# A change to a kernel

A Trainium2 kernel in raw Bass. Each change is traced through the code before it is run; then its result is given, and at the end why.

## The inputs

The reference program's inputs, by name, type and shape:

~~~text
L0_attn_x: float32 [4, 1024, 128]
L0_attn_w_q: float32 [128, 1024]
L0_attn_w_k: float32 [128, 1024]
L0_attn_w_v: float32 [128, 1024]
L0_attn_w_proj: float32 [1024, 128]
L0_attn_b_proj: float32 [128]
L0_attn_ln_gamma: float32 [128]
L0_attn_ln_beta: float32 [128]
L0_ffn_gate_w: float32 [32, 128]
L0_ffn_gate_bias: float32 [32]
L0_ffn_w_gate: float32 [32, 64, 128]
L0_ffn_w_up: float32 [32, 64, 128]
L0_ffn_w_down: float32 [32, 128, 64]
L0_ffn_sh_gate: float32 [128, 128]
L0_ffn_sh_up: float32 [128, 128]
L0_ffn_sh_down: float32 [128, 128]
L1_attn_W_qkv: float32 [128, 384]
L1_attn_b_qkv: float32 [384]
L1_attn_W_out: float32 [128, 128]
L1_attn_b_out: float32 [128]
L1_ffn_Wg: float32 [128, 8]
L1_ffn_bg: float32 [8]
L1_ffn_W1: float32 [8, 128, 512]
L1_ffn_b1: float32 [8, 512]
L1_ffn_W2: float32 [8, 512, 128]
L1_ffn_b2: float32 [8, 128]
L1_ffn_gamma: float32 [128]
L1_ffn_beta: float32 [128]
L2_attn_A_real: float32 [128]
L2_attn_A_imag: float32 [128]
L2_attn_B_real: float32 [128]
L2_attn_B_imag: float32 [128]
L2_attn_C_real: float32 [128]
L2_attn_C_imag: float32 [128]
L2_attn_D: float32 [128]
L2_ffn_w_router: float32 [128, 8]
L2_ffn_b_router: float32 [8]
L2_ffn_w1: float32 [8, 128, 512]
L2_ffn_b1: float32 [8, 512]
L2_ffn_w2: float32 [8, 512, 128]
L2_ffn_b2: float32 [8, 128]
L3_attn_Wq: float32 [128, 256]
L3_attn_bq: float32 [256]
L3_attn_Wk: float32 [128, 256]
L3_attn_bk: float32 [256]
L3_attn_Wv: float32 [128, 256]
L3_attn_bv: float32 [256]
L3_attn_Wg: float32 [128, 256]
L3_attn_bg: float32 [256]
L3_attn_Wo: float32 [256, 128]
L3_attn_bo: float32 [128]
L3_ffn_index_b: int32 [256]
L3_ffn_index_t: int32 [256]
L3_ffn_sw1: float32 [64, 128]
L3_ffn_sb1: float32 [64]
L3_ffn_sw2: float32 [64, 128]
L3_ffn_sb2: float32 [64]
L3_ffn_sw3: float32 [128, 64]
L3_ffn_sb3: float32 [128]
L3_ffn_s_ln_g: float32 [64]
L3_ffn_s_ln_b: float32 [64]
L3_ffn_sg_w: float32 [1, 128]
L3_ffn_sg_b: float32 [1]
L3_ffn_eg_w: float32 [8, 128]
L3_ffn_eg_b: float32 [8]
L3_ffn_exp_bias: float32 [8]
L3_ffn_ew1: float32 [8, 64, 128]
L3_ffn_eb1: float32 [8, 64]
L3_ffn_ew2: float32 [8, 64, 128]
L3_ffn_eb2: float32 [8, 64]
L3_ffn_ew3: float32 [8, 128, 64]
L3_ffn_eb3: float32 [8, 128]
L3_ffn_sel_ln_g: float32 [64]
L3_ffn_sel_ln_b: float32 [64]
~~~

## The kernel

This version passes the check below. Parts that the changes do not touch are left out, as marked.

~~~python
import concourse.bass as bass
from concourse import mybir
from contextlib import ExitStack
F32 = mybir.dt.float32
F16 = mybir.dt.float16
BF16 = mybir.dt.bfloat16
I32 = mybir.dt.int32
U32 = mybir.dt.uint32
ALU = mybir.AluOpType
ACT = mybir.ActivationFunctionType
AX = mybir.AxisListType
P = 128
D = 128
BATCH, SEQ = 4, 1024
TOK = BATCH * SEQ
NT = TOK // P
CH = 512
NCH = TOK // CH
TPC = CH // P
DMA = 16
# ... lines 21 to 23 left out
class Stage:
    def __init__(self, nc, name):
        self.nc, self.name, self.stack, self.sems = nc, name, ExitStack(), []
# ... lines 27 to 33 left out
    def sb(self, name, shape, dt=F32):
        return self.stack.enter_context(self.nc.sbuf_tensor(f"{self.name}_{name}", shape, dt))
    def ps(self, name, shape, dt=F32):
        return self.stack.enter_context(self.nc.psum_tensor(f"{self.name}_{name}", shape, dt))
    def sem(self, name):
        self.sems.append(self.nc.alloc_semaphore(f"{self.name}_{name}"))
        return self.sems[-1]
    def block(self):
        return self.stack.enter_context(self.nc.Block())
class Chain:
    def __init__(self, eng, sem):
        self.eng, self.sem, self.n = eng, sem, 0
    def __call__(self, ins, base=0):
        self.n += 1
        ins.then_inc(self.sem, 1)
        self.eng.wait_ge(self.sem, base + self.n)
def rows(dram):
    return dram.rearrange("(t p) d -> p t d", p=P)
def over(ap, shape):
    return ap.to_broadcast(shape)
def make_identity(nc, ident):
    with Stage(nc, "ident") as st:
        cleared, made = st.sem("cleared"), st.sem("made")
        block = st.block()
        @block.gpsimd
        def _(pool):
            nc.gpsimd.memset(ident[:], 0.0).then_inc(cleared, 1)
            pool.wait_ge(cleared, 1)
# ... lines 62 to 123 stand in the diff
    KT = SEQ // P
    NC = SEQ // CH
    UPC = KT
    U = UPC * NC
    STEPS = U // 2
    NI = BATCH * groups
    NPROB = 8
    LEAD = U - 12
    PER_HALF = U // NC
    X_SCALE, W_SCALE = 2.0 ** 4, 2.0 ** 6
    MADE = 1.0 / (X_SCALE * W_SCALE)
    SCALE = {"q": HD ** -0.5 * MADE, "k": MADE, "v": MADE}
    PARTS = ((0, 0), (0, 1), (1, 0))
    PIECES = (("k", 0), ("k", 1), ("q", 0), ("q", 1), ("v", 0), ("v", 1))
    WHICH = {"q": 0, "k": 1, "v": 2}
# ... lines 139 to 147 left out
    with Stage(nc, "attn0") as st:
        x_all = [st.sb(f"x_all{n}", [P, TOK], F16) for n in range(2)]
        xb, w = ([st.sb(f"{n}{part}", [P, 2] + shape, F16) for part in range(2)] for n, shape in (("xb", [SEQ]), ("w", [3, P])))
        hi, lo = st.sb("hi", [P, 2, 2, SEQ], F16), st.sb("lo", [P, 2, 2, SEQ], F16)
# ... lines 152 to 154 left out
        shift, sel = st.sb("shift", [P, 2, SEQ], BF16), st.sb("sel", [P, P], BF16)
        half_max, ones = st.sb("half_max", [P, heads, KT, 2]), st.sb("ones", [P, 32])
# ... lines 157 to 159 left out
        w_in = prob[:].rearrange("p n h q -> p (n h q)")[:, 0:3 * SEQ].rearrange("p (n e) -> p n e", n=3)
        w_all = [esum[:].rearrange("p s c h q -> p (s c h q)")[:, part * 2 * SEQ:(part + 1) * 2 * SEQ].bitcast(F16)[:, 0:3 * SEQ]
                 .rearrange("p (n e) -> p n e", n=3) for part in range(2)]
        score = st.ps("score", [P, 2, heads, CH])
# ... lines 164 to 177 stand in the diff
        def iterations(eng, body):
            body(0, 0, True, False)
            with eng.Fori(0, (NI - 2) // 2) as j:
                body(2 * j + 1, 1, False, False)
                body(2 * j + 2, 0, False, False)
            body(NI - 1, 1, False, True)
# ... lines 184 to 189 stand in the diff
            c, j = divmod(u - NPROB, UPC)
            return 2 * ADDS * i + ADDS * c + max(j, 1)
        @block.sync
        def _(sp):
            def load_in(i, slot, split_w):
                b, g = i // groups % BATCH, i % groups
                for part in range(2):
                    sp.dma_start(xb[part][:, slot, :], x_all[part][:, bass.ds(b * SEQ, SEQ)]).then_inc(in_loaded[slot], DMA)
                    sp.dma_start(w[part][:, slot, :, :], split_w[part][:, :, bass.ds(g * P, P)]).then_inc(in_loaded[slot], DMA)
            def factors(i, slot):
                sp.wait_ge(sums_read, i + 1)
                for j in range(NC * heads):
                    sp.dma_start(sums_d[slot, j:j + 1, :], sums[j * 32:j * 32 + 1, :]).then_inc(sums_out, DMA)
# ... lines 203 to 210 left out
            def lower(i, slot, c):
# ... lines 212 to 216 left out
                for h in range(heads):
                    sp.dma_start(shift[h * HD:h * HD + 1, slot, c * CH:(c + 1) * CH],
                                 max_d[slot, c].rearrange("(h a t) q -> h a (t q)", h=heads, a=1)[h]).then_inc(shift_in[slot], DMA)
# ... lines 220 to 224 left out
            def body(i, slot, first, final):
                if not final:
                    sp.wait_ge(made, len(PIECES) * (i + 1))
                    load_in(i + 2, slot, w_d)
                lower(i, slot, 1)
                if not first:
                    factors(i - 1, 1 - slot)
                if not final:
# ... lines 233 to 256 stand in the diff
            nc.gpsimd.memset(sel[:], 1.0).then_inc(consts, 1)
            nc.gpsimd.memset(nmax[:], 0.0).then_inc(consts, 1)
            nc.gpsimd.memset(shift[:], 0.0).then_inc(consts, 1)
            def body(i, slot, first, final):
                for c in range(NC):
                    own = esum[:, slot, c, :, :]
                    for j in range(1, UPC):
                        u = c * UPC + j
                        pool.wait_ge(exped, U * i + u + 1)
# ... lines 266 to 273 stand in the diff
                        else:
                            pool.wait_ge(added, ADDS * (NC * i + c) + j - 1)
                            before = own
                        nc.gpsimd.tensor_tensor(own, before, prob[:, u % NPROB, :, :], ALU.add).then_inc(added, 1)
                        if (c, j) in OUT_PARTS and not first:
                            normalise(i - 1, 1 - slot, OUT_PARTS[c, j])
            def normalise(i, slot, part):
                if part == 0:
                    pool.wait_ge(inv_back, DMA * heads * (i + 1))
                    pool.wait_ge(read_out, NC * (i + 1))
                width = NC * CH // len(OUT_PARTS)
                c, q = divmod(part * width, CH)
                own = out[:, slot, c, q:q + width]
                nc.gpsimd.tensor_tensor(own, own, invB[:, c, q:q + width], ALU.mult).then_inc(normed, 1)
            iterations(pool, body)
            for part in range(len(OUT_PARTS)):
                normalise(NI - 1, 1, part)
        @block.tensor
        def _(pe):
            mm = nc.tensor.matmul
# ... lines 294 to 300 stand in the diff
                for n, (ks, qs) in enumerate(((hi, hi), (hi, lo), (lo, hi), (None, None))):
                    if ks is None and t == 0:
                        pe.wait_ge(shift_in[slot], DMA * heads * (NC * (i // 2) + c + 1))
                    for h in range(heads):
                        r = rows_of(h)
                        if ks is None:
                            last = mm(score[:, u % 2, h, :], sel[r, :], shift[r, slot, queries], start=False, stop=True)
                        else:
                            last = mm(score[:, u % 2, h, :], ks[r, slot, WHICH["k"], keys], qs[r, slot, WHICH["q"], queries],
                                      start=(n == 0), stop=False)
                last.then_inc(scored, 1)
            def look(i, slot, m, first):
                t, half = divmod(m, 2)
                if m == 0:
# ... lines 315 to 342 stand in the diff
                c, t = divmod(u, UPC)
                pe.wait_ge(exped, U * i + u + 1)
                if u == 0:
                    pe.wait_ge(v_ready, 2 * (i + 1))
# ... lines 347 to 358 left out
            def body(i, slot, first, final):
# ... lines 360 to 363 left out
                for s in range(STEPS):
# ... lines 365 to 372 left out
                    if s in BEFORE and not final:
# ... lines 374 to 378 left out
                        elif n == 5:
                            pe.wait_ge(v_ready, 2 * (i + 1) + 1)
                        else:
                            pe.wait_ge(lo_ready, 4 * (i + 1) + n)
# ... lines 383 to 385 left out
                    if s == K1_STEP and not final:
                        pe.wait_ge(lo_ready, 4 * (i + 1) + 1)
                        project(i + 1, 1 - slot, 1)
                    elif s == SUM_STEP and not first:
                        if final:
                            pe.wait_ge(v_ready, 2 * (i + 1))
# ... lines 392 to 404 stand in the diff
            iterations(pe, body)
            pe.wait_ge(sums_read, NI - 1)
            total(NI - 1, 1)
        @block.scalar
        def _(act):
            def exp(i, u, first):
                act.wait_ge(scored, U * i + u + 1)
                if not (first and u < NPROB):
# ... lines 413 to 426 stand in the diff
                if c == 0 and any_before:
                    act.wait_ge(out_stored, DMA * (i - 1))
                nc.scalar.activation(out[:, slot, c, :], acc[:], ACT.Copy).then_inc(read_out, 1)
            def read_sums(i, any_before):
# ... lines 431 to 433 left out
                nc.scalar.activation(sums[:], small[:], ACT.Copy).then_inc(sums_read, 1)
            def body(i, slot, first, final):
                for s in range(STEPS):
# ... lines 437 to 441 left out
                    if s == K1_STEP + 1 and not final:
                        take(i + 1, 1 - slot, 1)
                    elif s == SUM_STEP + 1 and not first:
                        read_sums(i - 1, True)
                    exp(i, u + 1, first)
                    if s in BEFORE and not final:
# ... lines 448 to 459 stand in the diff
            iterations(act, body)
            read(NI - 1, 1, 1, False)
            read_sums(NI - 1, True)
# ... lines 463 to 472 stand in the diff
                V.tensor_reduce(nmax[:, c, 0:heads * TPC].rearrange("p (h t) -> p h t", h=heads), half_max[:, :, tiles, :], AX.X, ALU.min
                                ).then_inc(merged, 1)
            def turn(i, c, any_before):
                dve.wait_ge(merged, NC * i + c + 1)
# ... lines 477 to 487 stand in the diff
                V.reciprocal(flat[:], flat[:]).then_inc(inverted, 1)
            def body(i, slot, first, final):
                def beside(u):
                    n, _, m = item_of(i, slot, u)
                    if not (final and u >= LEAD):
# ... lines 493 to 502 left out
                for s in range(STEPS):
# ... lines 504 to 506 left out
                    if s == K1_STEP + 1 and not final:
                        take_low(i + 1, 1 - slot, 1)
                    beside(u + 1)
                    then(u + 1)
                    if BEFORE.get(s, 4) < 4 and not final:
# ... lines 512 to 530 stand in the diff
    HEADS, R = 16, 8
    HG = 4
    PAIR = 2
    NP = HG // PAIR
    COL = P // HG
    NG = HEADS // HG
# ... lines 537 to 539 left out
    NI = BATCH * NG
    KT = SEQ // P
    NQ = SEQ // CH
    STEPS = NQ * KT
    U = STEPS * NP
    TILES = U * PAIR
    NPROB = 4 * HG
    RING = 3
    NPEEK = 2
    LEAD = 9
    HALF_ITEMS = U // NQ
# ... lines 551 to 556 left out
    with Stage(nc, "attn1") as st:
# ... lines 558 to 560 left out
        half_max = st.sb("half_max", [P, 2, HG, KT])
# ... lines 562 to 564 left out
        peek = st.ps("peek", [P, NPEEK, PAIR, CH])
        score = st.ps("score", [P, RING, CH])
        acc = st.ps("acc", [P, CH])
        loaded, v_loaded, shift_in = ([st.sem(f"{n}{s}") for s in range(2)] for n in ("loaded", "v_loaded", "shift_in"))
        shift_out, cleared, ones_made = st.sem("shift_out"), st.sem("cleared"), st.sem("ones_made")
        stored = [st.sem(f"stored{half}") for half in range(NQ)]
        peeked, maxed, merged, max_ready, scored, exped, weighed, read_out = (
            st.sem(n) for n in ("peeked", "maxed", "merged", "max_ready", "scored", "exped", "weighed", "read_out"))
        block = st.block()
# ... lines 574 to 738 left out
            def maximum(i, m):
                c, pair, t, half = m // HALF_ITEMS, m // KT % NP, m // HALF_ITEMS * TPC + m % KT // 2, m % 2
                dve.wait_ge(peeked, U * i + m + 1)
                V.tensor_reduce(half_max[:, half, PAIR * pair:PAIR * (pair + 1), t], peek[:, m % NPEEK, :, :], AX.X, ALU.max, negate=True
                                ).then_inc(maxed, 1)
# ... lines 744 to 774 left out
def output_projection(nc, name, o_d, sums_d, scale, w, bias, residual, s, beside=None):
# ... lines 776 to 782 left out
        acc = st.ps("acc", [P, 2, TPC, D])
        job = beside(st) if beside else None
        consts, inverted, divided = (st.sem(n) for n in ("consts", "inverted", "divided"))
        o_loaded = [st.sem(f"o_loaded{n}") for n in range(2)]
        projected, summed, biased = st.sem("projected"), st.sem("summed"), st.sem("biased")
        block = st.block()
# ... lines 789 to 795 left out
        def _(pool):
            if job:
                job.run(pool, nc)
# ... lines 799 to 804 left out
            def load(i, slot, first):
                if not first:
                    sp.wait_ge(projected, i - 1)
                sp.dma_start(o[:, slot, :, :], o_d.rearrange("(k p) t -> p k t", p=P)[:, :, bass.ds(i * CH, CH)]
                             ).then_inc(o_loaded[slot], DMA)
                if sums_d is not None:
                    sp.dma_start(sums[:, slot, :, :], sums_d.rearrange("(k p) t -> p k t", p=P)[:, :, bass.ds(i * CH, CH)]
                                 ).then_inc(o_loaded[slot], DMA)
# ... lines 813 to 854 left out
def project_and_route_stage(nc, ident, o_d, w, bias, s, xnT, router, router_bias, cT_d, beside, gated):
    KH = o_d.shape[0] // P
    E = 32
    PARTS = 3
# ... lines 859 to 864 left out
        score, pick, tmp = (st.sb(n, [P, NT, E]) for n in ("score", "pick", "masked"))
        parts = st.sb("parts", [P, NT, PARTS, E], BF16)
# ... lines 867 to 870 left out
        before = st.sb("before", [P, 8, 8])
# ... lines 872 to 874 left out
        acc = st.ps("acc", [P, 2, TPC, D])
# ... lines 876 to 879 left out
        consts, projected, biased, summed = (st.sem(n) for n in ("consts", "projected", "biased", "summed"))
        o_loaded = [st.sem(f"o_loaded{n}") for n in range(2)]
        names = ("router_in", "made", "table_stored", "w_turned", "w_ready", "logits", "route_step", "scored", "parts_ready", "b_turned", "b_copied")
        (router_in, made, stored, w_turned, w_ready, logits, route_step, scored, parts_ready, b_turned, b_copied) = (st.sem(n) for n in names)
        gated_in = st.sem("gated_in")
        block = st.block()
# ... lines 886 to 905 left out
        def _(pool):
            nc.gpsimd.memset(before[:], 1.0).then_inc(made, 1)
            nc.gpsimd.tensor_copy(ident16[:], ident[:]).then_inc(made, 1)
            pool.wait_ge(made, 2)
            nc.gpsimd.affine_select(out=before[:], in_=before[:], compare_op=ALU.is_ge, fill=0.0, base=-1,
                                    pattern=[[1, 8], [-1, 8]], channel_multiplier=0).then_inc(made, 1)
            job.square(pool, nc)
# ... lines 913 to 942 left out
        def _(act):
            job.root(act, nc)
            act.wait_ge(logits, 1)
            nc.scalar.activation(score[:], lg[:], ACT.Sigmoid).then_inc(scored, 1)
# ... lines 947 to 1044 left out
def combine_stage(nc, name, ident, x, s, s_norm, f_d, f_turned, f_norm, x_out, xn_d, xnT):
    NG = 4
    GT = NT // NG
    wide = [P, GT, D]
    norm = s_norm or f_norm
# ... lines 1050 to 1055 left out
        stats, moments = st.sb("stats", [P, 2, GT, 6]), st.sb("moments", [P, 2, GT, 2])
        var, std, rstd, shift = (st.sb(n, [P, 2, GT]) for n in ("var", "std", "rstd", "shift"))
        gamma, beta = (st.sb(n, [P, D]) for n in ("gamma", "beta")) if norm else (None, None)
        ftp = st.ps("ftp", [P, 2, GT, D]) if f_turned else None
        tp = st.ps("tp", [P, 2, GT * P])
        consts, dve_step, f_tp = st.sem("consts"), st.sem("dve_step"), st.sem("f_tp")
        loaded = [st.sem(f"loaded{g}") for g in range(NG)]
        var_in, std_in, factors_in, normed_in, ready_in = (st.sem(f"{n}_in") for n in ("var", "std", "factors", "normed", "ready"))
        var_x, std_x, factors_x, xn_ready = (st.sem(n) for n in ("var_x", "std_x", "factors_x", "xn_ready"))
        summed, gated, x_ready = (st.sem(n) for n in ("summed", "gated", "x_ready"))
        turned, evacuated, stored = (st.sem(n) for n in ("turned", "evacuated", "stored"))
        block = st.block()
# ... lines 1068 to 1090 left out
            def statistics(n, src, eps, ready):
                for t in range(GT):
                    last = V.bn_stats(stats[:, n, t, :], src[:, t, :])
                link(last)
                for t in range(GT):
                    last = V.bn_aggr(moments[:, n, t, :], stats[:, n, t, :])
                link(last)
                V.tensor_scalar(var[:, n, :].unsqueeze(2), moments[:, n, :, 1:2], eps, None, ALU.add).then_inc(ready, 1)
# ... lines 1099 to 1211 left out
            def evacuate(g):
                act.wait_ge(turned, g + 1)
                nc.scalar.activation(xnT[:, g * GT * P:(g + 1) * GT * P], tp[:, g % 2, :], ACT.Copy).then_inc(evacuated, 1)
# ... lines 1215 to 1232 left out
    def __init__(self, ctx, nc, weights):
        self.HT = 17
        self.weights = weights
        self.raw = ctx.enter_context(nc.sbuf_tensor("gated_raw", [P, 3, self.HT, P], F32))
    def load(self, sp, loaded):
        w_gate, w_up, w_down, sh_gate, sh_up, sh_down = self.weights
        for n, (src, sh) in enumerate(((w_gate, sh_gate), (w_up, sh_up), (w_down, sh_down))):
# ... lines 1240 to 1268 left out
        acc = st.ps("acc", [P, CH])
        c_loaded, made, acted, tmp_ready, mixed, h_high, h_split, summed, copied = (
            st.sem(n) for n in ("c_loaded", "made", "acted", "tmp_ready", "mixed", "h_high", "h_split", "summed", "copied"))
        first_up, second_up, w_turned, w_high, w_split, x_high, x_split = (
            st.sem(n) for n in ("first_up", "second_up", "w_turned", "w_high", "w_split", "x_high", "x_split"))
        block = st.block()
# ... lines 1275 to 1289 left out
        def _(sp):
            sp.dma_start(cT[:], cT_d[:, :]).then_inc(c_loaded, DMA)
# ... lines 1292 to 1365 left out
            def high(i, slot, k, any_before):
                s = (slot * HT + k) % 2
                act.wait_ge(mixed, i * HT + k + 1)
                if any_before:
                    act.wait_ge(summed, i * HT + k - 1)
                nc.scalar.activation(h_parts[0][:, s, :], h[:, s, :], ACT.Copy).then_inc(h_high, 1)
# ... lines 1372 to 1436 left out
    def __init__(self, ctx, nc, name, weights_d):
        self.weights_d = weights_d
        E, _, F = weights_d[0].shape
        self.w2 = ctx.enter_context(nc.sbuf_tensor(f"{name}_w2", [P, E * F], F32))
    def load(self, sp, loaded):
        w2_d = self.weights_d[2]
        sp.dma_start(self.w2[:].rearrange("p (k d) -> p k d", d=D), w2_d.rearrange("e (k p) d -> p (e k) d", p=P)).then_inc(loaded, DMA)
# ... lines 1444 to 1449 left out
    def __init__(self, st, held, send_d, share_d, xs_d, weights, blank_d=None):
        self.held, self.send_d, self.share_d, self.xs_d, self.weights, self.blank_d = held, send_d, share_d, xs_d, weights, blank_d
        self.share = st.sb("share", [P, 2, NT])
        self.send = st.sb("send", [P, 2, NT], I32)
        self.rows = st.sb("sent_rows", [P, NT, ROW])
        self.loaded, self.sent, self.weights_in = st.sem("send_loaded"), st.sem("sent"), st.sem("weights_in")
# ... lines 1456 to 1459 left out
    def load(self, sp):
        sp.dma_start(self.send[:], self.send_d[:]).then_inc(self.loaded, DMA)
        sp.dma_start(self.share[:], self.share_d[:]).then_inc(self.loaded, DMA)
# ... lines 1463 to 1497 left out
        self.nc, self.o_d, self.sums_d, self.inv_d, self.scale, self.w, self.bias, self.s = nc, o_d, sums_d, inv_d, scale, w, bias, s
# ... lines 1499 to 1502 left out
        self.w_in, self.sums_in, self.inv_out, self.o_in, self.inverted, self.scaled, self.divided, self.projected, self.summed = (
            st.sem(n) for n in ("w_in", "sums_in", "inv_out", "o_in", "inverted", "scaled", "divided", "proj_done", "proj_summed"))
# ... lines 1505 to 1507 left out
    def tiles(self, r):
        return range(r * self.AT, (r + 1) * self.AT)
    def load(self, sp):
        sp.dma_start(self.sums[:], self.pieces(self.sums_d)).then_inc(self.sums_in, DMA)
        sp.dma_start(self.wt[:], self.w).then_inc(self.w_in, DMA)
        sp.dma_start(self.bias_b[:], broadcast_rows(self.bias)).then_inc(self.w_in, DMA)
        sp.dma_start(self.o[:], self.o_d[:]).then_inc(self.o_in, DMA)
# ... lines 1515 to 1521 left out
    def invert(self, dve):
        V = self.nc.vector
        dve.wait_ge(self.sums_in, DMA)
        V.reciprocal(self.sums[:], self.sums[:]).then_inc(self.inverted, 1)
        dve.wait_ge(self.w_in, 2 * DMA)
        V.tensor_scalar(self.wt[:], self.wt[:], self.scale, None, ALU.mult).then_inc(self.scaled, 1)
# ... lines 1528 to 1530 left out
        own = slice(i * CH, (i + 1) * CH)
# ... lines 1532 to 1541 left out
    def take(self, dve, bank, r):
        dve.wait_ge(self.projected, r + 1)
        own = self.tiles(r)
        self.nc.vector.tensor_tensor(self.s[:, own[0]:own[-1] + 1, :], bank[:].rearrange("p (t d) -> p t d", d=D),
                                     self.bias_b[:].unsqueeze(1).to_broadcast([P, len(own), D]), ALU.add).then_inc(self.summed, 1)
def sorted_experts_stage(nc, name, ident, blocks, xs_d, expert_d, weights, y_d, beside=None):
# ... lines 1548 to 1568 left out
        (consts, x_turned, x_copied, projected, gelu_done, summed, b2_ready, y_ready, b1_turned, b1_ready) = (st.sem(n) for n in names)
        stored, kept = st.sem("stored"), st.sem("kept")
        loaded, w1_in = ([st.sem(f"{n}{u}") for u in range(UNROLL)] for n in ("loaded", "w1_in"))
        job = beside(st) if beside else None
        block = st.block()
# ... lines 1574 to 1744 left out
    HEADS, HD, GROUP = 16, 8, 4
# ... lines 1746 to 1753 left out
        part = [st.sb(f"part{n}", [P, 2, TOK], BF16) for n in range(3)]
# ... lines 1755 to 1759 left out
        score, shifted, mask, hot, weight, rank, place, place2 = (
            st.sb(n, full) for n in ("score", "shifted", "mask", "hot", "weight", "rank", "place", "place2"))
        pair, pair2 = st.sb("pair", four), st.sb("pair2", four)
        before = st.sb("before", [P, E, E])
# ... lines 1764 to 1768 left out
        slot, wsel = st.sb("slot", [P, 2, NT]), st.sb("wsel", [P, 2, NT])
        send_i = st.sb("send_i", [P, 2, NT], I32)
        first_i, first = st.sb("first_i", [P, blocks], I32), st.sb("first", [P, blocks])
        past, owner, owner_i = st.sb("past", [1, blocks, E]), st.sb("owner", [1, blocks]), st.sb("owner_i", [1, blocks], I32)
        ps = st.ps("ps", [P, SLOTS, CH])
# ... lines 1774 to 1776 left out
        w_in, consts, filled, high, rested, middle, low, v_ready, stored = (st.sem(n) for n in names)
# ... lines 1778 to 1781 left out
        block = st.block()
# ... lines 1783 to 2018 left out
        self.turns, self.turn_tmp = st.sb("turns", [P, 3, self.LOG]), st.sb("turn_tmp", [P, 3])
        self.kept = st.sb("kept", [P, self.KEPT, SEQ])
        self.tmp, self.tmp2 = st.sb("tmp", [P, SEQ]), st.sb("tmp2", [P, SEQ])
        self.par_in, self.step, self.squared, self.rooted, self.finished, self.stored = (
            st.sem(n) for n in ("par_in", "step", "squared", "rooted", "finished", "stored"))
        self.based, self.turn_step, self.turned, self.doubled = (st.sem(n) for n in ("based", "turn_step", "turned", "doubled"))
    def load(self, sp):
        for n, vec in enumerate(self.vecs):
            sp.dma_start(self.par[:, n:n + 1], column(vec)).then_inc(self.par_in, DMA)
    def store(self, sp):
        sp.wait_ge(self.doubled, 1)
        for own in (slice(0, 2), slice(4, 5)):
# ... lines 2031 to 2034 left out
    def root(self, act, nc):
        act.wait_ge(self.squared, 1)
        nc.scalar.activation(self.cols[:, 12:13], self.cols[:, 0:1], ACT.Sqrt).then_inc(self.rooted, 1)
    def begin(self, dve, nc):
        self.dve, self.V, self.link = dve, nc.vector, Chain(dve, self.step)
        V, link = self.V, self.link
# ... lines 2041 to 2089 left out
        last = self.V.tensor_tensor(self.sn, self.sn, self.t, ALU.mult)
# ... lines 2091 to 2095 left out
    def turn(self, part, k):
        return self.turns[:, part, k:k + 1]
    def square(self, pool, nc):
        G, link = nc.gpsimd, Chain(pool, self.turn_step)
# ... lines 2100 to 2119 left out
        V, link, n = self.V, self.link, 1 << k
# ... lines 2121 to 2125 left out
        link(V.scalar_tensor_tensor(out=Er[:, n:2 * n], in0=Ei[:, 0:n], scalar=nsn, in1=tmp[:, 0:n], op0=ALU.mult, op1=ALU.add))
# ... lines 2127 to 2249 left out
            def statistics(n, src, eps, ready):
                for t in range(GT):
                    last = V.bn_stats(stats[:, n, t, :], src[:, t, :])
                link(last)
                for t in range(GT):
                    last = V.bn_aggr(moments[:, n, t, :], stats[:, n, t, :])
                link(last)
                V.tensor_scalar(var[:, n, :].unsqueeze(2), moments[:, n, :, 1:2], eps, None, ALU.add).then_inc(ready, 1)
# ... lines 2258 to 2450 left out
            def evacuate(g):
                act.wait_ge(turned, g + 1)
                nc.scalar.activation(xnT[:, g * GT * P:(g + 1) * GT * P], tp[:, g % 2, :], ACT.Copy).then_inc(evacuated, 1)
# ... lines 2454 to 2498 left out
    def load(self, sp, index_in, inputs_in):
        for m in range(self.M):
            for dst, src in ((self.ib, self.index_b), (self.it, self.index_t)):
                sp.dma_start(dst[:, m:m + 1], column(src[m * P:(m + 1) * P])).then_inc(index_in, DMA)
        for dst, src in self.pairs:
            sp.dma_start(dst, src).then_inc(inputs_in, DMA)
# ... lines 2505 to 2565 left out
            def load(ready, *pairs):
                for dst, src in pairs:
                    sp.dma_start(dst, src).then_inc(ready, DMA)
# ... lines 2569 to 2722 left out
            def root(g):
                act.wait_ge(var_ready, g + 1)
                nc.scalar.activation(std[:], var[:], ACT.Sqrt).then_inc(std_ready, 1)
# ... lines 2726 to 2802 left out
            def normalise(g):
                zs = z[:, g % 2, :, :]
                dve.wait_ge(std_ready, g + 1)
                link(V.reciprocal(mean[:], std[:]))
                V.tensor_tensor(zs, zs, over(mean[:].unsqueeze(2), four), ALU.mult).then_inc(z_ready, 1)
# ... lines 2808 to 2858 left out
def routed_ffn_stage(nc, ident, f_d, chosen):
    M = chosen.M
# ... lines 2861 to 3015 left out
def recurrent_block_kernel(nc, a, out):
    def scratch(name, shape, dt=F32):
        return nc.dram_tensor(name, shape, dt).ap()
    def inputs(prefix, names):
        return [a[prefix + n] for n in names.split()]
    xn = scratch("xn", [TOK, D])
# ... lines 3022 to 3027 left out
    with ExitStack() as ctx:
        ident = ctx.enter_context(nc.sbuf_tensor("identity", [P, P], F32))
        xnT = ctx.enter_context(nc.sbuf_tensor("xnT", [P, TOK], F32))
        x, s = (ctx.enter_context(nc.sbuf_tensor(n, [P, NT, D], F32)) for n in ("x", "s"))
        make_identity(nc, ident)
# ... lines 3033 to 3041 stand in the diff
            gated = GatedInputs(held, nc, inputs("L0_ffn_", "w_gate w_up w_down sh_gate sh_up sh_down"))
            project_and_route_stage(nc, ident, o0.rearrange("g r t -> (g r) t"), a["L0_attn_w_proj"], a["L0_attn_b_proj"], s, xnT,
                                    a["L0_ffn_gate_w"], a["L0_ffn_gate_bias"], cT,
                                    lambda st: SsmPowers(st, *inputs("L2_attn_", "A_real A_imag B_real B_imag C_real C_imag"), powers), gated)
# ... lines 3046 to 3052 left out
        with ExitStack() as held:
            weights = ExpertWeights(held, nc, "experts1", inputs("L1_ffn_", "W1 b1 W2 b2"))
# ... lines 3055 to 3060 left out
        with ExitStack() as held:
            weights = ExpertWeights(held, nc, "experts2", inputs("L2_ffn_", "w1 b1 w2 b2"))
# ... lines 3063 to 3088 left out
~~~

## The check

Each version is built for the chip and then run in the instruction-level simulator with its race detector on. The run must end, and the outputs must be finite and agree with the reference within bounds. A version can fail by a data race, a semaphore race, a deadlock, NaN or inf, wrong values, a read of memory that it has not written, or a refusal by the build. The simulator fills memory that was never written with NaN and refuses most reads of bytes that still belong to an earlier tile. The race detector takes semaphore waits and drains, with what follows from them, as order. Queue order serves between TensorE's matmuls and transposes, except in the row-tile case below; on another engine it does not order a compute instruction's write after an earlier compute instruction's read, whatever the distance. It also counts as data races, when nothing orders them, two engines on one PSUM bank and 32-partition quadrant, reads included; two matmuls from different row tiles of one tiling mode into one bank and quadrant; and two Pool instructions in which different Q7 cores both read or both write the same 16 partitions, the cores being counted from each operand's start partition. A wait on an engine's compute instruction covers its earlier compute instructions. Most reads of SBUF or PSUM bytes last written under another tensor's name are refused, padding included.

## Change 1, to the kernel above

~~~diff
--- before.py
+++ after.py
@@ -62,62 +62,68 @@
             nc.gpsimd.affine_select(out=ident[:], in_=ident[:], compare_op=ALU.not_equal, fill=1.0, base=0,
                                     pattern=[[-1, P]], channel_multiplier=1).then_inc(made, 1)
             pool.wait_ge(made, 1)
-def layernorm_stage(nc, ident, x_d, x, xn, xnT):
+class FirstNorm:
     NG = 4
     GT = NT // NG
-    with Stage(nc, "norm0") as st:
-        stats, moments = st.sb("stats", [P, NT, 6]), st.sb("moments", [P, NT, 2])
-        var, std, rstd = st.sb("var", [P, NT]), st.sb("std", [P, NT]), st.sb("rstd", [P, NT])
-        tp = st.ps("tp", [P, 2, GT * P])
-        loaded = [st.sem(f"loaded{g}") for g in range(NG)]
-        dve_step, var_ready, std_ready, xn_ready = (st.sem(n) for n in ("dve_step", "var_ready", "std_ready", "xn_ready"))
-        turned, evacuated = st.sem("turned"), st.sem("evacuated")
-        block = st.block()
-        @block.sync
-        def _(sp):
-            for g in range(NG):
-                sp.dma_start(x[:, g * GT:(g + 1) * GT, :], rows(x_d)[:, g * GT:(g + 1) * GT, :]).then_inc(loaded[g], DMA)
-        @block.vector
-        def _(dve):
-            link = Chain(dve, dve_step)
-            for g in range(NG):
-                c = slice(g * GT, (g + 1) * GT)
-                dve.wait_ge(loaded[g], DMA)
-                tiles = range(g * GT, (g + 1) * GT)
-                for t in tiles:
-                    last = nc.vector.bn_stats(stats[:, t, :], x[:, t, :])
-                link(last)
-                for t in tiles:
-                    last = nc.vector.bn_aggr(moments[:, t, :], stats[:, t, :])
-                link(last)
-                nc.vector.tensor_scalar(var[:, c].unsqueeze(2), moments[:, c, 1:2], 1e-5, None, ALU.add).then_inc(var_ready, 1)
-                dve.wait_ge(std_ready, g + 1)
-                link(nc.vector.reciprocal(rstd[:, c], std[:, c]))
-                for t in tiles:
-                    last = nc.vector.tensor_scalar(xn[:, t, :], x[:, t, :], moments[:, t, 0:1], rstd[:, t:t + 1], ALU.subtract, ALU.mult)
-                last.then_inc(xn_ready, 1)
-        @block.tensor
-        def _(pe):
-            for g in range(NG):
-                pe.wait_ge(xn_ready, g + 1)
-                if g >= 2:
-                    pe.wait_ge(evacuated, g - 1)
-                for t in range(GT):
-                    last = nc.tensor.transpose(tp[:, g % 2, t * P:(t + 1) * P], xn[:, g * GT + t, :], ident[:])
-                last.then_inc(turned, 1)
-        @block.scalar
-        def _(act):
-            def root(g):
-                c = slice(g * GT, (g + 1) * GT)
-                act.wait_ge(var_ready, g + 1)
-                nc.scalar.activation(std[:, c], var[:, c], ACT.Sqrt).then_inc(std_ready, 1)
-            root(0)
-            for g in range(NG):
-                if g + 1 < NG:
-                    root(g + 1)
-                act.wait_ge(turned, g + 1)
-                nc.scalar.activation(xnT[:, g * GT * P:(g + 1) * GT * P], tp[:, g % 2, :], ACT.Copy).then_inc(evacuated, 1)
-def wide_attention_stage(nc, ident, xnT, w_q, w_k, w_v, o_d, sums_d, inv_d, max_d, w_d):
+    def __init__(self, st, nc, ident, x_d, x, xn, xnT, turns):
+        self.nc, self.ident, self.x_d, self.x, self.xn, self.xnT, self.turns = nc, ident, x_d, x, xn, xnT, turns
+        self.stats, self.moments = st.sb("stats", [P, NT, 6]), st.sb("moments", [P, NT, 2])
+        self.var, self.std, self.rstd, self.shift = (st.sb(n, [P, NT]) for n in ("norm_var", "norm_std", "norm_rstd", "norm_shift"))
+        self.loaded = [st.sem(f"x_in{g}") for g in range(self.NG)]
+        self.step, self.var_ready, self.std_ready, self.xn_ready, self.scale_ready, self.turned, self.evacuated = (
+            st.sem(n) for n in ("norm_step", "var_ready", "std_ready", "xn_ready", "scale_ready", "x_turned", "x_evacuated"))
+    def tiles(self, g):
+        return range(g * self.GT, (g + 1) * self.GT)
+    def own(self, g):
+        return slice(g * self.GT, (g + 1) * self.GT)
+    def load(self, sp):
+        for g in range(self.NG):
+            sp.dma_start(self.x[:, self.own(g), :], rows(self.x_d)[:, self.own(g), :]).then_inc(self.loaded[g], DMA)
+    def begin(self, dve):
+        self.dve, self.link = dve, Chain(dve, self.step)
+    def statistics(self, g):
+        V, c = self.nc.vector, self.own(g)
+        self.dve.wait_ge(self.loaded[g], DMA)
+        for t in self.tiles(g):
+            last = V.bn_stats(self.stats[:, t, :], self.x[:, t, :])
+        self.link(last)
+        for t in self.tiles(g):
+            last = V.bn_aggr(self.moments[:, t, :], self.stats[:, t, :])
+        self.link(last)
+        V.tensor_scalar(self.var[:, c].unsqueeze(2), self.moments[:, c, 1:2], 1e-5, None, ALU.add).then_inc(self.var_ready, 1)
+    def invert(self, g):
+        V, c = self.nc.vector, self.own(g)
+        self.dve.wait_ge(self.std_ready, g + 1)
+        self.link(V.reciprocal(self.rstd[:, c], self.std[:, c]))
+        V.scalar_tensor_tensor(out=self.shift[:, c].unsqueeze(2), in0=self.moments[:, c, 0:1], scalar=-1.0, in1=self.rstd[:, c].unsqueeze(2),
+                               op0=ALU.mult, op1=ALU.mult).then_inc(self.scale_ready, 1)
+    def normalise_first(self):
+        V = self.nc.vector
+        self.dve.wait_ge(self.std_ready, 1)
+        self.link(V.reciprocal(self.rstd[:, self.own(0)], self.std[:, self.own(0)]))
+        for t in self.tiles(0):
+            last = V.tensor_scalar(self.xn[:, t, :], self.x[:, t, :], self.moments[:, t, 0:1], self.rstd[:, t:t + 1], ALU.subtract, ALU.mult)
+        last.then_inc(self.xn_ready, 1)
+    def root(self, act, g):
+        act.wait_ge(self.var_ready, g + 1)
+        self.nc.scalar.activation(self.std[:, self.own(g)], self.var[:, self.own(g)], ACT.Sqrt).then_inc(self.std_ready, 1)
+    def normalise(self, act, g):
+        act.wait_ge(self.scale_ready, g)
+        for t in self.tiles(g):
+            last = self.nc.scalar.activation(self.xn[:, t, :], self.x[:, t, :], ACT.Identity, scale=self.rstd[:, t:t + 1],
+                                             bias=self.shift[:, t:t + 1])
+        last.then_inc(self.xn_ready, 1)
+    def turn(self, pe, g):
+        pe.wait_ge(self.xn_ready, g + 1)
+        if g >= 2:
+            pe.wait_ge(self.evacuated, g - 1)
+        for n, t in enumerate(self.tiles(g)):
+            last = self.nc.tensor.transpose(self.turns[g % 2][:, n * P:(n + 1) * P], self.xn[:, t, :], self.ident[:])
+        last.then_inc(self.turned, 1)
+    def evacuate(self, act, g):
+        act.wait_ge(self.turned, g + 1)
+        self.nc.scalar.activation(self.xnT[:, g * self.GT * P:(g + 1) * self.GT * P], self.turns[g % 2], ACT.Copy).then_inc(self.evacuated, 1)
+def wide_attention_stage(nc, xnT, normed_by, w_q, w_k, w_v, o_d, sums_d, inv_d, max_d, w_d):
     HD = 64
     heads = P // HD
     groups = w_q.shape[1] // P
@@ -164,14 +170,16 @@
         peek = st.ps("peek", [P, heads, CH])
         acc = st.ps("acc", [P, CH])
         small = st.ps("small", [P, CH])
-        names = ("w_loaded", "w_stored", "all_hi", "all_lo", "consts", "made", "hi_ready", "lo_ready", "v_ready", "peeked", "maxed", "merged",
+        norm = normed_by(st, [score[:, n, :, :].rearrange("p h q -> p (h q)") for n in range(2)])
+        assert norm.NG == BATCH and norm.GT * P == SEQ
+        names = ("w_stored", "all_hi", "all_lo", "consts", "made", "hi_ready", "lo_ready", "v_ready", "peeked", "maxed", "merged",
                  "max_ready", "scored", "exped", "added", "weighed", "read_out", "summed", "sums_read", "inverted", "normed")
-        (w_loaded, w_stored, all_hi, all_lo, consts, made, hi_ready, lo_ready, v_ready, peeked, maxed, merged,
+        (w_stored, all_hi, all_lo, consts, made, hi_ready, lo_ready, v_ready, peeked, maxed, merged,
          max_ready, scored, exped, added, weighed, read_out, summed, sums_read, inverted, normed) = (st.sem(n) for n in names)
         sums_out, flat_in, inv_out, inv_back, out_stored = (
             st.sem(n) for n in ("sums_out", "flat_in", "inv_out", "inv_back", "out_stored"))
         in_loaded, shift_in = ([st.sem(f"{n}{s}") for s in range(2)] for n in ("in_loaded", "shift_in"))
-        shift_out = st.sem("shift_out")
+        shift_out, w_loaded = st.sem("shift_out"), [st.sem(f"w_loaded{n}") for n in range(3)]
         block = st.block()
         INS = 4
         rows_of = lambda h: slice(h * HD, (h + 1) * HD)
@@ -184,6 +192,10 @@
         def inputs():
             tokens = [(xnT[:, b * SEQ:(b + 1) * SEQ], [x[:, b * SEQ:(b + 1) * SEQ] for x in x_all], X_SCALE) for b in range(BATCH)]
             return tokens[:1] + [(w_in[:, n, :], [part[:, n, :] for part in w_all], W_SCALE) for n in range(3)] + tokens[1:]
+        def first_piece(n):
+            return (small[:], acc[:], peek[:, 0, :], peek[:, 1, :], small[:], acc[:])[n]
+        def first_look(m):
+            return (score[:, 0, :, :], score[:, 1, :, :], peek[:])[m % 3] if m < PER_HALF else (peek[:], score[:, 1, :, :])[m % 2]
         def item_of(i, slot, u):
             return (i + 1, 1 - slot, u - LEAD) if u >= LEAD else (i, slot, u - LEAD + U)
         def adds_before(i, u):
@@ -233,24 +245,23 @@
                     lower(i + 1, 1 - slot, 0)
                 if not first:
                     store(i - 1, 1 - slot)
+            norm.load(sp)
             for which, src in enumerate((w_q, w_k, w_v)):
-                sp.dma_start(w_in[:, which, :], src).then_inc(w_loaded, DMA)
+                sp.dma_start(w_in[:, which, :], src).then_inc(w_loaded[which], DMA)
             sp.wait_ge(all_lo, 4)
-            load_in(0, 0, w_all)
             load_in(1, 1, w_all)
             for part in range(2):
                 sp.dma_start(w_d[part], w_all[part]).then_inc(w_stored, DMA)
+            sp.wait_ge(consts, 4)
+            lower(0, 0, 0)
             sp.wait_ge(all_lo, 3 + BATCH)
             sp.wait_ge(w_stored, 2 * DMA)
-            for n in range(2):
-                sp.wait_ge(in_loaded[n], INS * DMA)
-            sp.wait_ge(consts, 4)
-            lower(0, 0, 0)
+            sp.wait_ge(in_loaded[1], INS * DMA)
             iterations(sp, body)
             factors(NI - 1, 1)
             store(NI - 1, 1)
             sp.wait_ge(out_stored, DMA * NI)
-            sp.wait_ge(in_loaded[0], DMA * INS * (NI // 2 + 1))
+            sp.wait_ge(in_loaded[0], DMA * INS * (NI // 2))
         @block.gpsimd
         def _(pool):
             nc.gpsimd.memset(ones[:], 1.0).then_inc(consts, 1)
@@ -266,8 +277,7 @@
                         if j == 1:
                             if c == 0 and first:
                                 pool.wait_ge(w_stored, 2 * DMA)
-                                for n in range(2):
-                                    pool.wait_ge(in_loaded[n], INS * DMA)
+                                pool.wait_ge(in_loaded[1], INS * DMA)
                             elif c == 0 and not first:
                                 pool.wait_ge(summed, i - 1)
                             before = prob[:, (u - 1) % NPROB, :, :]
@@ -294,7 +304,9 @@
             def scores(i, slot, u, first):
                 if u == 0:
                     pe.wait_ge(lo_ready, 4 * (i + 1))
-                if not (first and u < 2):
+                if first and u == 1:
+                    pe.wait_ge(maxed, U - LEAD)
+                elif not (first and u == 0):
                     pe.wait_ge(exped, U * i + u - 1)
                 c, t = divmod(u, UPC)
                 keys, queries = slice(t * P, (t + 1) * P), slice(c * CH, (c + 1) * CH)
@@ -315,28 +327,39 @@
                     pe.wait_ge(hi_ready, 4 * i + 3)
                 elif m == PER_HALF:
                     pe.wait_ge(hi_ready, 4 * i + 4)
-                if not (first and m == 0):
+                if not first:
                     pe.wait_ge(maxed, U * i + m)
+                elif m < 2:
+                    pe.wait_ge(norm.evacuated, BATCH - 1 + m)
+                elif m == 2:
+                    pe.wait_ge(lo_ready, 4)
+                elif m <= PER_HALF:
+                    pe.wait_ge(maxed, m - 2)
+                else:
+                    pe.wait_ge(maxed, m - 1)
+                place = first_look(m) if first else peek[:]
                 for h in range(heads):
                     r = rows_of(h)
-                    last = mm(peek[:, h, :], hi[r, slot, WHICH["q"], t * P:(t + 1) * P], hi[r, slot, WHICH["k"], half * CH:(half + 1) * CH],
+                    last = mm(place[:, h, :], hi[r, slot, WHICH["q"], t * P:(t + 1) * P], hi[r, slot, WHICH["k"], half * CH:(half + 1) * CH],
                               start=True, stop=True)
                 last.then_inc(peeked, 1)
-            def project(i, slot, n):
+            def project(i, slot, n, first=False):
                 what, half = PIECES[n]
-                if n == 0:
-                    pe.wait_ge(in_loaded[slot], DMA * INS * (i // 2 + 1))
+                if n == 0 and not first:
+                    pe.wait_ge(in_loaded[slot], DMA * INS * (i // 2 + slot))
+                tokens = [x[:, 0:SEQ] if first else xb[part][:, slot, :] for part, x in enumerate(x_all)]
+                weights = [every[:, WHICH[what], 0:P] if first else w[part][:, slot, WHICH[what], :] for part, every in enumerate(w_all)]
+                bank = first_piece(n) if first else small[:]
                 if what == "v":
                     for t in range(TPC):
                         for k, (px, pw) in enumerate(PARTS):
                             for h in range(heads):
-                                tokens = slice((half * TPC + t) * P + h * HD, (half * TPC + t) * P + (h + 1) * HD)
-                                last = mm(small[rows_of(h), t * P:(t + 1) * P], xb[px][:, slot, tokens], w[pw][:, slot, WHICH[what], :],
-                                          start=(k == 0), stop=(k == 2))
+                                own = slice((half * TPC + t) * P + h * HD, (half * TPC + t) * P + (h + 1) * HD)
+                                last = mm(bank[rows_of(h), t * P:(t + 1) * P], tokens[px][:, own], weights[pw], start=(k == 0), stop=(k == 2))
                 else:
                     for k, (px, pw) in enumerate(PARTS):
                         for h in range(heads):
-                            last = mm(small[rows_of(h), :], w[pw][:, slot, WHICH[what], rows_of(h)], xb[px][:, slot, half * CH:(half + 1) * CH],
+                            last = mm(bank[rows_of(h), :], weights[pw][:, rows_of(h)], tokens[px][:, half * CH:(half + 1) * CH],
                                       start=(k == 0), stop=(k == 2))
                 last.then_inc(made, 1)
             def weigh(i, slot, u, first):
@@ -392,13 +415,17 @@
                         else:
                             pe.wait_ge(lo_ready, 4 * (i + 1) + 3)
                         total(i - 1, 1 - slot)
+            norm.turn(pe, 0)
+            pe.wait_ge(all_lo, 4)
+            for n in range(4):
+                project(0, 0, n, True)
+            norm.turn(pe, 1)
+            for n in (4, 5):
+                pe.wait_ge(lo_ready, n - 3)
+                project(0, 0, n, True)
+            for g in range(2, BATCH):
+                norm.turn(pe, g)
             pe.wait_ge(consts, 4)
-            for n in range(len(PIECES)):
-                if 1 <= n <= 4:
-                    pe.wait_ge(lo_ready, n)
-                elif n == 5:
-                    pe.wait_ge(v_ready, 1)
-                project(0, 0, n)
             for m in range(U - LEAD):
                 look(0, 0, m, True)
             scores(0, 0, 0, True)
@@ -413,14 +440,15 @@
                     act.wait_ge(weighed, U * i + u - NPROB + 1)
                     act.wait_ge(added, adds_before(i, u))
                 nc.scalar.activation(prob[:, u % NPROB, :, :], score[:, u % 2, :, :], ACT.Exp).then_inc(exped, 1)
-            def take(i, slot, n):
+            def take(i, slot, n, first=False):
                 what, half = PIECES[n]
                 act.wait_ge(made, len(PIECES) * i + n + 1)
+                bank = first_piece(n) if first else small[:]
                 if what == "v":
-                    nc.scalar.activation(v[:, slot, half * TPC:(half + 1) * TPC, :], small[:].rearrange("p (t e) -> p t e", t=TPC),
+                    nc.scalar.activation(v[:, slot, half * TPC:(half + 1) * TPC, :], bank.rearrange("p (t e) -> p t e", t=TPC),
                                          ACT.Copy, scale=SCALE[what]).then_inc(v_ready, 1)
                 else:
-                    nc.scalar.activation(hi[:, slot, WHICH[what], half * CH:(half + 1) * CH], small[:], ACT.Copy,
+                    nc.scalar.activation(hi[:, slot, WHICH[what], half * CH:(half + 1) * CH], bank, ACT.Copy,
                                          scale=SCALE[what]).then_inc(hi_ready, 1)
             def read(i, slot, c, any_before):
                 act.wait_ge(weighed, U * i + (c + 1) * UPC)
@@ -448,12 +476,32 @@
                         take(i + 1, 1 - slot, BEFORE[s])
                     if not (final and s + 1 == STEPS):
                         exp(i, u + 2, first)
-            for n, (src, parts, scale) in enumerate(inputs()):
-                if n == 1:
-                    act.wait_ge(w_loaded, 3 * DMA)
+            def high(n):
+                src, parts, scale = inputs()[n]
+                if n < 1 or n > 3:
+                    act.wait_ge(norm.evacuated, max(n - 3, 0) + 1)
                 nc.scalar.activation(parts[0], src, ACT.Copy, scale=scale).then_inc(all_hi, 1)
-            for n in range(len(PIECES)):
-                take(0, 0, n)
+            norm.root(act, 0)
+            norm.evacuate(act, 0)
+            high(0)
+            for n in range(3):
+                act.wait_ge(w_loaded[n], DMA)
+                high(1 + n)
+            norm.root(act, 1)
+            for n in range(4):
+                take(0, 0, n, True)
+            norm.normalise(act, 1)
+            norm.evacuate(act, 1)
+            norm.root(act, 2)
+            norm.normalise(act, 2)
+            for n in (4, 5):
+                take(0, 0, n, True)
+            norm.root(act, 3)
+            norm.evacuate(act, 2)
+            norm.normalise(act, 3)
+            norm.evacuate(act, 3)
+            for b in range(1, BATCH):
+                high(3 + b)
             act.wait_ge(all_lo, 3 + BATCH)
             act.wait_ge(consts, 4)
             exp(0, 0, True)
@@ -463,10 +511,10 @@
         @block.vector
         def _(dve):
             V = nc.vector
-            def maximum(i, m):
+            def maximum(i, m, first=False):
                 t, half = divmod(m, 2)
                 dve.wait_ge(peeked, U * i + m + 1)
-                V.tensor_reduce(half_max[:, :, t, half], peek[:], AX.X, ALU.max, negate=True).then_inc(maxed, 1)
+                V.tensor_reduce(half_max[:, :, t, half], first_look(m) if first else peek[:], AX.X, ALU.max, negate=True).then_inc(maxed, 1)
             def merge(i, c):
                 dve.wait_ge(maxed, U * i + (c + 1) * PER_HALF)
                 tiles = slice(c * TPC, (c + 1) * TPC)
@@ -477,11 +525,11 @@
                 if any_before:
                     dve.wait_ge(shift_out, DMA * BLOCKS * (NC * (i - 1) + c + 1))
                 V.transpose(nmaxT[:, c, :], nmax[:, c, :]).then_inc(max_ready, 1)
-            def take_low(i, slot, n):
+            def take_low(i, slot, n, first=False):
                 what, half = PIECES[n]
                 dve.wait_ge(hi_ready, 4 * i + n + 1)
                 own = (slice(None), slot, WHICH[what], slice(half * CH, (half + 1) * CH))
-                V.scalar_tensor_tensor(out=lo[own], in0=small[:], scalar=SCALE[what], in1=hi[own],
+                V.scalar_tensor_tensor(out=lo[own], in0=first_piece(n) if first else small[:], scalar=SCALE[what], in1=hi[own],
                                        op0=ALU.mult, op1=ALU.subtract).then_inc(lo_ready, 1)
             def invert(i):
                 dve.wait_ge(flat_in, DMA * (i + 1))
@@ -512,19 +560,34 @@
                         take_low(i + 1, 1 - slot, BEFORE[s])
                     if s == INVERT_STEP and not first:
                         invert(i - 1)
-            for n, (src, parts, scale) in enumerate(inputs()):
+            def low(n):
+                src, parts, scale = inputs()[n]
                 dve.wait_ge(all_hi, n + 1)
                 V.scalar_tensor_tensor(out=parts[1], in0=src, scalar=scale, in1=parts[0], op0=ALU.mult, op1=ALU.subtract
                                        ).then_inc(all_lo, 1)
+            norm.begin(dve)
+            norm.statistics(0)
+            norm.normalise_first()
+            norm.statistics(1)
             for n in range(4):
-                take_low(0, 0, n)
+                low(n)
+            norm.invert(1)
+            norm.statistics(2)
+            for n in range(2):
+                take_low(0, 0, n, True)
+            norm.invert(2)
+            norm.statistics(3)
+            for n in range(2, 4):
+                take_low(0, 0, n, True)
+            norm.invert(3)
             dve.wait_ge(consts, 4)
             for m in range(U - LEAD):
-                maximum(0, m)
+                maximum(0, m, True)
                 if m == PER_HALF - 1:
                     merge(0, 0)
-                elif m == PER_HALF:
                     turn(0, 0, False)
+            for n in range(4, 3 + BATCH):
+                low(n)
             iterations(dve, body)
             invert(NI - 1)
 def narrow_attention_stage(nc, ident, q_d, k_d, v_d, o_d, l_d, max_d, beside):
@@ -3033,9 +3096,9 @@
         def sorted_experts(layer, blocks, weights, beside=None):
             sorted_experts_stage(nc, f"experts{layer}", ident, blocks, sorted_x[0:blocks * P, :], owner[:, 0:blocks], weights,
                                  picked[layer - 1], beside)
-        layernorm_stage(nc, ident, a["L0_attn_x"].rearrange("b t d -> (b t) d"), x, s, xnT)
         o0 = scratch("o0", [8, P, TOK])
-        wide_attention_stage(nc, ident, xnT, *inputs("L0_attn_", "w_q w_k w_v"), o0, scratch("sums0", [2, 4, CH]),
+        wide_attention_stage(nc, xnT, lambda st, turns: FirstNorm(st, nc, ident, a["L0_attn_x"].rearrange("b t d -> (b t) d"), x, s, xnT, turns),
+                             *inputs("L0_attn_", "w_q w_k w_v"), o0, scratch("sums0", [2, 4, CH]),
                              scratch("inv0", [2, 4, CH]), scratch("max0", [2, 2, 8, P], BF16), scratch("w0", [2, P, 3, SEQ], F16))
         powers = scratch("powers", [P, SsmPowers.KEPT, SEQ])
         with ExitStack() as held:
~~~

### Trace

1. Hunks in order.
- `layernorm_stage` becomes `FirstNorm`, with SBUF stats, moments, var, std, rstd and shift. It adds semaphores `x_in0..3` and seven counters. Its transposes go to `turns`, and groups 1 to 3 are normalised on ScalarE.
- Set-up: `turns` is `score[:, n]`, two banks each; `w_loaded` becomes three semaphores.
- `first_piece` (small, acc, peek0, peek1, small, acc) and `first_look` (score0, score1, peek, by m).
- SP: `load_in(0, 0, ...)` goes, `lower(0,0,0)` moves up, the final `in_loaded[0]` count drops.
- Pool: waits `in_loaded[1]` only.
- PE: waits of `scores`, `look` and `project`; a new prologue.
- ACT and DVE: `take`, `take_low` and `maximum` gain `first`; new prologues.
- Kernel: the separate norm stage call goes.

2. Constants: NT=32, GT=8, SEQ=1024, UPC=8, U=16, LEAD=4, PER_HALF=8, NI=32, and 12 first looks. PSUM: score 4 banks, peek 2, acc 1, small 1, which is 8. `turns[n]` is [P, 1024] fp32, so eight transposes of 128 columns fit exactly. No PSUM is added. New SBUF is 768+256+4*128 = 1536 bytes per partition, a small growth.

3. Does the prologue deadlock? DVE: statistics(0) gives var 1. ACT root(0) gives std 1. `normalise_first` gives xn_ready 1. PE turn(0) gives turned 1, and ACT evacuates and does high(0..3). DVE does statistics(1), then low(0..3), so all_lo is 4. PE projects 0..3 without another wait. ACT root(1) needs var 2, already issued, then takes 0..3. DVE invert(1) gives scale 1, and ACT normalise(1) gives xn_ready 2. PE turn(1) gives turned 2, and ACT evacuates and roots 2 (var 3, after invert(1)). DVE take_low 0 and 1 need hi 1 and 2; invert(2) gives scale 2. PE projects 4 and 5 on lo 1 and 2. ACT normalise(2), takes 4 and 5, root(3) (var 4). DVE take_low 2 and 3, invert(3). PE turn(2) needs xn 3 and evacuated 1; ACT evacuate(2), normalise(3); PE turn(3) needs xn 4 and evacuated 2. No cycle.

4. Can `xn_ready` be met by different increments, since DVE gives 1 and ACT the rest? ACT's first follows `act.wait_ge(self.scale_ready, g)` with g=1. That is raised by a DVE instruction after the `last` of `normalise_first`, and a wait on an engine's compute instruction covers its earlier compute instructions. The increments are totally ordered.

5. Are norm operands ordered? `link` stands after bn_stats, bn_aggr and reciprocal, so the `scalar_tensor_tensor` reads completed moments and rstd. The Trainium skill warns that a [P,1] statistic is read stale without a semaphore. Here ACT waits scale_ready ≥ g, and DVE's first use follows link. ScalarE takes scale and bias as [128,1] pointers; x*rstd + (-mean*rstd) is the same norm. All shapes of the shift operation are [P,8,1]. ACT reads x after the DMA through DVE's `loaded` wait.

6. Evacuation and splits. high(0) waits evacuated 1; high(4..6) wait 2, 3, 4 from `max(n - 3, 0) + 1`. Each w_loaded[n] carries one DMA and is waited at 16. low(n) waits all_hi n+1. PE waits all_lo 4, which brings both halves of x_all batch 0 and of all three weights. The first item has b=0 and g=0, so `x[:, 0:SEQ]` and `every[:, WHICH[what], 0:P]` are the bytes the removed load copied.

7. Piece banks. project(4) rewrites small: `pe.wait_ge(lo_ready, n - 3)` is 1, so DVE took it, after ACT. project(5) rewrites acc on lo 2. PE writing peek1 while ACT reads peek0 are two banks. take_low(n) waits hi n+1, so ACT has left that bank, and its next take is another. acc next belongs to `weigh`, whose u==0 wait is `v_ready, 2 * (i + 1)`, after take(5). The n=0 branch of the later projection into small is left out; its last reader is now take(4), earlier than before.

8. Look places.
- m=0 score0: evacuated 3, group 2 read out. m=1 score1: evacuated 4. m=2 peek: lo_ready 4, pieces 2 and 3 taken.
- m=3 to 7 wait maxed 1 to 5, exactly the reading of m-3.
- m=8 peek, last m=5: maxed 6. m=9 score1, last m=7: maxed 8. m=10 peek, last m=8: maxed 9. m=11 score1, last m=9: maxed 10.
DVE uses the same `first_look(m)`. Row tile h always writes bank h of its pair, so different row tiles never share a bank. The earlier full-array writes there are followed by real waits.

9. From look to scores. scores u=0 writes score0, last read at m=6; PE already waited maxed 10 at m=11. u=1 writes score1 and waits maxed 12, the last first look. u=2 waits exped 1. DVE reaches 12 without needing PE's scores. What do looks 12 to 15 pass as `first`? The call is left out. The old text skipped the wait at `first and m == 0`, and the body of item 0 also looks at item 1 with m=0, so a True there would already have skipped a needed wait. Those calls therefore take the ordinary branch, peek with maxed 12 upward, m=10 being its last use.

10. Aliases. w_in lies in prob. exp(0,0) waits all_lo 7, and DVE's seventh low waited all_hi 7, so ACT's own reads and DVE's are complete. w_all lies in esum, now read by PE too. Does Pool's first esum write wait for PE? It waits exped 2, after scored 2, after the projections in PE order; `w_stored` and `in_loaded[1]` cover the DMA readers. The dropped slot 0 wait had its load removed with it.

11. Load counts. project(i) waits 64*(i//2+slot): i=1 gives 64 on slot 1 (prologue load); i=2 gives 64 on slot 0 (body 0); i=3 gives 128. Slot 0 loads come from i=0,2..30, sixteen in all, equal to NI//2. load_in(4,0) waits made 18, after item 2's projection has waited, so its count cannot be filled early. load_in(1,1) reads batch 0 and the weights, complete at all_lo 4; later batches are read after all_lo 7.

12. Early `lower(0,0,0)`: SP waits consts 4, and DVE's turn(0,0) comes after m=7 on merged 1. merge waits maxed 8, which is half_max tiles 0..3. No PE, ACT or DVE prologue step up to there needs a later SP instruction. DVE then finishes four looks and low(4..6), releasing SP and ACT from all_lo 7. No circle.

13. Weighing: every reused bank and aliased buffer closes on a count that matches its last reader. The riskiest new access is the first looks and scores sharing score, closed by `pe.wait_ge(maxed, U - LEAD)` for score1 and by m=11's maxed 10 for score0. What remains is the unseen calls of `look` and `maximum` in the bodies. The forecast is a pass.

Verdict before the run: it passes the check (chance of passing: 88 in 100).

### Result

The version passed the check. It also gave the right result on a Trainium2 chip.

## Why change 1 passed

A near version failed with a data race:

~~~text
RaceCondition: Single-core race (core 0)
READ(xnT) without proper synchronization with prior op WRITE(xnT) which is Activation instruction #2, but this READ is only synchronized with Activation instructions through #1.
Prior Instruction I-2249 : ACT Activation wait:S[attn0_x_turned]>=1 out=[dt.float32@xnT_set:[[4096, 128], [1, 1024]]] in=[dt.float32@attn0_score_set:[[2048, 128], [1, 1024]], 0, 1, 0] func=ActivationFunctionType.Copy  update:S[attn0_x_evacuated]++1
Current Instruction I-2250 : ACT Activation out=[dt.float16@attn0_x_all0_set:[[4096, 128], [1, 1024]]] in=[dt.float32@xnT_set:[[4096, 128], [1, 1024]], 0, 16, 0] func=ActivationFunctionType.Copy  update:S[attn0_all_hi]++1
~~~

From that version to this one:

~~~diff
--- before.py
+++ after.py
@@ -479,4 +479,6 @@
             def high(n):
                 src, parts, scale = inputs()[n]
+                if n < 1 or n > 3:
+                    act.wait_ge(norm.evacuated, max(n - 3, 0) + 1)
                 nc.scalar.activation(parts[0], src, ACT.Copy, scale=scale).then_inc(all_hi, 1)
             norm.root(act, 0)
~~~

The place most easily broken is ScalarE reading back its own output. `evacuate(act, 0)` writes columns 0 to 1023 of `xnT`, and `high(0)` reads those same columns next on the same engine. The line that keeps this right is `act.wait_ge(norm.evacuated, max(n - 3, 0) + 1)`. It waits for 1 at n=0 and for 2, 3 and 4 at n=4, 5 and 6, the counts of the four batches. For n=1 to 3 the source is `w_in`, ordered by the wait on `w_loaded[n - 1]` before the call.

The near version lacks only that wait. Its message names the pair: the Copy I-2249 writes `xnT` and raises `attn0_x_evacuated`, and I-2250 reads `xnT` into `attn0_x_all0` with no wait. I-2249 is Activation #2, after `root(0)`, and the read is ordered only through #1.

The deciding rule comes from the message and the check: queue order on ScalarE does not order a read after an earlier write. The Trainium skill's VectorE page agrees, saying that a same-engine read-after-write needs a semaphore, with stale reads measured on VectorE and for a ScalarE accumulator output. It measures no ScalarE copy pair of this shape, so harm from the near version on the chip is not run. Without the wait, `high(6)`, which follows `evacuate(act, 3)` with only `high(4)` and `high(5)` between them, would likely race too (not run).

The trace in hindsight. The forecast was right. Step 6 holds the deciding fact, "high(0) waits evacuated 1; high(4..6) wait 2, 3, 4", and the counts recompute. It does not say that writer and reader are both on ScalarE, nor that queue order would not serve there, and step 13 ranks the shared score banks as riskier. The first-look counts in step 8 (1 to 5, then 6, 8, 9, 10) and the 16 slot 0 loads in step 11 also recompute. Step 9 rested on left-out calls, and step 7 left one branch open. The pass shows that neither place fails the check.

To carry over. When a stage is merged into another so that one ScalarE instruction reads what an earlier ScalarE instruction wrote, check for a wait on the writer's own semaphore with the count of that very piece, since a block boundary or another engine no longer stands between them.
